# Top-2 mixture-of-experts, state-space mixer, second mixture-of-experts, with layer norms

A Trainium2 kernel in raw Bass, and a series of changes to it. Each change is traced through the code, then its result is given.

The block runs an expert layer, a convolution and state-space mixer, and the expert layer again over 2048 tokens held in `X` as 16 tiles of 128. Each engine has its own program, and counting semaphores alone order them. In `experts(layer)` the Pool engine gathers token rows by indirect DMA, the tensor engine multiplies 39 expert tiles with weights in three rotating buffers, the scalar and vector engines apply bias and ReLU, and the results are scattered back through `YS`. The mixer walks four batches of four chunks, with six projections per batch, and the eight PSUM banks `PS[0]` to `PS[7]` serve many uses in turn. Layer-norm roots after the first expert layer are computed on Pool, and each group of four tiles of `X` is updated in place until the sync engine writes it out.

## The inputs

The reference program's inputs, by name, type and shape:

~~~text
L0_attn_x: float32 [4, 512, 128]
L0_attn_in_proj_w: float32 [772, 128]
L0_attn_conv_w: float32 [512, 4]
L0_attn_conv_b: float32 [512]
L0_attn_dt_bias: float32 [4]
L0_attn_A_log: float32 [4]
L0_attn_D: float32 [4]
L0_attn_norm_w: float32 [256]
L0_attn_out_proj_w: float32 [128, 256]
L0_attn_ln_w: float32 [128]
L0_attn_ln_b: float32 [128]
L0_ffn_Wr: float32 [128, 8]
L0_ffn_br: float32 [8]
L0_ffn_W1: float32 [8, 128, 512]
L0_ffn_b1: float32 [8, 512]
L0_ffn_W2: float32 [8, 512, 128]
L0_ffn_b2: float32 [8, 128]
~~~

## The kernel

This version passes the check below. Parts that the changes do not touch are left out, as marked.

~~~python
import concourse.bass as bass
from concourse import mybir
from contextlib import ExitStack
F32 = mybir.dt.float32
F16 = mybir.dt.float16
BF16 = mybir.dt.bfloat16
I32 = mybir.dt.int32
U32 = mybir.dt.uint32
ALU = mybir.AluOpType
ACT = mybir.ActivationFunctionType
AX = mybir.AxisListType
ds = bass.ds
P = 128
BATCH, SEQ, D = 4, 512, 128
TOK = BATCH * SEQ
NT = TOK // P
NC = SEQ // P
NE, HID, KTOP = 8, 512, 2
HC = HID // P
NG = KTOP * NT
SLOT_TILES = NG + NE - 1
TRIO = 3
SLOTS = KTOP * TOK
DENSE = SLOTS // P
XG_RING, YS_RING = 8, 12
W1W = HID + HC
W2W = HC * D + 1
INNER, STATE, HEADS, HD, TAPS = 256, 128, 4, 64, 4
CONV = INNER + 2 * STATE
IC = INNER // P
VECS = NE * HC + CONV // P + IC + NE
EPS = 1e-5
LEAST_DECAY = -100.0
RSQRT_SEED = float(0x5F3759DF)
ROUND_TO_P = 1.5 * 2.0 ** 30
MID_PAIR = SLOTS // 2
ROOT_INNER = 16.0
assert ROOT_INNER ** 2 == INNER
Z0, DT0, X0 = 0, INNER, INNER + HEADS
WCOLS = 2 * INNER + 2 * STATE + HEADS
# ... lines 41 to 46 left out
    def settle(self):
        self.engine.wait_ge(self.sem, self.n)
    def link(self, instruction):
        self.done(instruction)
        self.settle()
BLOCKS = (2, 3, 0, 1, 4, 5)
def beyond(i, n):
    return not (isinstance(i, int) and i < n)
ARRIVALS = [(t,) for t in range(6)] + [(t, t + 1) for t in range(6, DENSE, 2)]
ARRIVAL_STEP = [t - 2 for t in range(6)] + [4, 5] + [(4 * p + 1) // 3 for p in range(5, DENSE // 2)]
GROUP_OF = [g for g, tiles in enumerate(ARRIVALS) for _ in tiles]
LEAVES = [(t, t + 1) for t in range(0, DENSE - 4, 2)] + [(t,) for t in range(DENSE - 4, DENSE)]
FINAL = ((0, 4), (4, 8), (8, 12), (12, 14), (14, 16))
TURN_AT = (1, 2, 5, 3, 4)
LEAVE_STEP = [tiles[-1] + NE for tiles in LEAVES]
def arrivals_at(step):
    return [g for g, at in enumerate(ARRIVAL_STEP) if at == step]
# ... lines 64 to 69 left out
def macaron_block(nc, x, in_proj_w, conv_w, conv_b, dt_bias, A_log, D_skip, norm_w, out_proj_w,
                  ln_w, ln_b, Wr, br, W1, b1, W2, b2, out):
    ctx = ExitStack()
    with ctx:
        def sb(name, shape, dt=F32):
            return ctx.enter_context(nc.sbuf_tensor(name, shape, dt))
        def sem(name):
            return ctx.enter_context(nc.semaphore(name))
        X = sb("X", [P, NT, D])
        XN = sb("XN", [P, NT, D])
        XNT = sb("XNT", [P, TOK])
# ... lines 81 to 88 left out
        WT = sb("WT", [P, WCOLS])
# ... lines 90 to 158 left out
        XG = sb("XG", [P, XG_RING, D])
# ... lines 160 to 162 left out
        H = [sb(f"H{u}", [P, HC, P]) for u in range(TRIO)]
        YT_all = sb("YT_all", [P, SLOTS + P])
        YS = sb("YS", [P, YS_RING, D])
        Y = YT_all[:, 0:SLOTS].rearrange("p (t k d) -> p t k d", k=KTOP, t=NT)
# ... lines 167 to 185 left out
        S = sb("S", [P, INNER])
# ... lines 187 to 191 left out
        O = sb("O", [P, NT, D + 1])
        res, fin = halves[:, 0, :, :], halves[:, 1, :, :]
        PS = [ctx.enter_context(nc.psum_tensor(f"PS{i}", [P, 512], F32)) for i in range(8)]
        xn_dram = nc.dram_tensor("xn_rows", [TOK, D], F32, kind="Internal").ap()
        y_dram = nc.dram_tensor("y_rows", [SLOTS, D], F32, kind="Internal").ap()
# ... lines 197 to 199 left out
        s_w = sem("s_w")
        s_const = sem("s_const")
        s_iota = sem("s_iota")
        s_prep = sem("s_prep")
        s_w1s = sem("s_w1s")
        s_pool = sem("s_pool")
        s_side = sem("s_side")
        s_dve = sem("s_dve")
        s_act = sem("s_act")
        s_near = sem("s_near")
        s_xf = sem("s_xf")
        s_wrm = sem("s_wrm")
        s_wrc = sem("s_wrc")
        s_var0 = sem("s_var0")
        s_root0 = sem("s_root0")
        s_root1 = sem("s_root1")
        s_root2 = sem("s_root2")
        s_root3 = sem("s_root3")
        s_var2 = sem("s_var2")
# ... lines 219 to 289 left out
        s_oc = sem("s_oc")
        s_lnb = sem("s_lnb")
        block = ctx.enter_context(nc.Block())
        xf = x.rearrange("b s d -> (b s) d").rearrange("(t p) d -> p t d", p=P)
        of = out.rearrange("b s d -> (b s) d").rearrange("(t p) d -> p t d", p=P)
        N_CONST = 10
        QUARTER = NG // 4
        PARTS = (1, 2, 0, 3)
        LOGIT_BANK = (2, 2, 1, 0)
        TURN_BANK = (0, 5, 6, 7, 3)
        LAST_BANK = (1, 2, 4, 0, 0)
        EARLIER = NT - NC
        N_PARAMS = 13 + 2 * IC
        WR, PARAMS, WEIGHTS = 16 * 2, 16 * N_PARAMS, 16 * (1 + NE)
        def wait_xn(engine, g):
            if g in (1, 2):
                engine.wait_ge(s_xn[1], NT + g * NC)
            else:
                engine.wait_ge(s_xn[0], NC * (1 if g == 0 else 2))
        def load_outputs(engine, layer, groups):
            for u in range(YS_RING):
                engine.wait_ge(s_sc[u], 16 * ring_uses(u, YS_RING) * (layer + 1))
            rows = y_dram.rearrange("(p t k) d -> p t k d", t=NT, k=KTOP)
            for g in groups:
                tiles = slice(g * NC, (g + 1) * NC)
                engine.dma_start(Y[:, tiles, :, :].rearrange("p t k d -> p (t k d)"),
                                 rows[:, tiles, :, :].rearrange("p t k d -> p (t k d)")).then_inc(s_yl[g], 16)
        @block.sync
        def _(sp_):
# ... lines 319 to 344 left out
            for layer in range(2):
# ... lines 346 to 348 left out
                for j in range(SLOT_TILES):
                    w = j % TRIO
                    e = sp_.value_load(te_i[0:1, j:j + 1], min_val=0, max_val=NE - 1)
                    if layer * SLOT_TILES + j >= TRIO:
                        sp_.wait_ge(s_ytw, layer * SLOT_TILES + j - TRIO + 1)
                    sp_.dma_start(W2B[w][:], W2S[:, ds(e, 1), :].rearrange("p a d -> p (a d)")).then_inc(s_w2[w], 16)
                load_outputs(sp_, layer, range(BATCH))
            for g in range(BATCH):
                if g < BATCH - 1:
                    sp_.wait_ge(s_comb, 2 + g + 1)
                else:
                    sp_.wait_ge(s_comb_pool, 4)
                sp_.dma_start(of[:, g * NC:(g + 1) * NC, :], X[:, g * NC:(g + 1) * NC, :]).then_inc(s_out, 16)
            sp_.wait_ge(s_out, 16 * BATCH)
        def heads(ap):
            return ap.rearrange("p (h d) -> p h d", h=HEADS)
        def by_chunk(k, q):
            return (decay[:, k, ds(q, 1), :].rearrange("p a h -> p (a h)").unsqueeze(2)
                    .broadcast_to([P, HEADS, HD]))
        @block.gpsimd
        def _(pool):
            g = nc.gpsimd
            st = Steps(pool, s_pool)
            st.done(g.memset(ones[:], 1.0))
# ... lines 373 to 392 left out
            small = dict(allow_small_or_imprecise_dtypes=True)
            g.iota(iota_e[:], pattern=[[1, NE]], base=0, channel_multiplier=0, **small).then_inc(s_const, 1)
            g.iota(iota_t[:], pattern=[[P, NT]], base=0, channel_multiplier=0, **small).then_inc(s_const, 1)
            g.iota(iota_st[:], pattern=[[1, SLOT_TILES]], base=0, channel_multiplier=0, **small).then_inc(s_const, 1)
            g.iota(iota_n[:], pattern=[[-1, P]], base=0, channel_multiplier=0, **small).then_inc(s_const, 1)
            g.iota(pair[:], pattern=[[1, KTOP], [KTOP, NT]], base=-MID_PAIR,
                   channel_multiplier=NG, **small).then_inc(s_const, 1)
            g.iota(iota_a[:], pattern=[[1, DENSE], [0, NG]], base=0, channel_multiplier=0, **small).then_inc(s_iota, 1)
            def experts(layer):
                pool.wait_ge(s_xnd, 16 * BATCH * (layer + 1))
                pool.wait_ge(s_rows, layer + 1)
                for i in range(DENSE):
                    u = i % XG_RING
                    if i >= XG_RING:
                        pool.wait_ge(s_xt, layer * len(ARRIVALS) + GROUP_OF[i - XG_RING] + 1)
                    g.indirect_dma_start(out=XG[:, u, :], out_offset=None, in_=xn_dram,
                                         in_offset=bass.IndirectOffsetOnAxis(ap=rows_in[:, i:i + 1], axis=0)
                                         ).then_inc(s_gath[u], 16)
                for m, tiles in enumerate(LEAVES):
                    pool.wait_ge(s_ysc, layer * len(LEAVES) + m + 1)
                    for i in tiles:
                        u = i % YS_RING
                        g.indirect_dma_start(out=y_dram, in_=YS[:, u, :], in_offset=None,
                                             out_offset=bass.IndirectOffsetOnAxis(ap=rows_out[:, i:i + 1], axis=0)
                                             ).then_inc(s_sc[u], 16)
            def add_output(k, g_, gated):
                xb = X[:, g_ * NC:(g_ + 1) * NC, :]
                pool.wait_ge(s_gated, gated)
                return g.tensor_tensor(xb, xb, (Y1, Y2)[k][:, g_ * NC:(g_ + 1) * NC, :], ALU.add)
            def root(out, square, least, lo, hi):
                st.link(g.tensor_scalar(rv[:, lo:hi], square, least, None, ALU.add))
                return g.tensor_tensor(out[:, lo:hi], rv[:, lo:hi], minus_half[:, lo:hi], ALU.pow)
            def root0(k):
                lo, hi = k * NC, (k + 1) * NC
                pool.wait_ge(s_var0, hi)
                root(rs, mv[:, lo:hi, 1], EPS, lo, hi).then_inc(s_root0, 1)
            def join_first():
                st.link(add_output(0, 1, 1))
                add_output(1, 1, 2).then_inc(s_comb_pool, 1)
                root0(0)
                st.link(add_output(0, 2, 3))
                add_output(1, 2, 4).then_inc(s_comb_pool, 1)
                root0(1)
                pool.wait_ge(s_comb, 2)
                add_output(1, 3, 5).then_inc(s_comb_pool, 1)
                root0(2)
                root0(3)
            def join_last():
                st.link(add_output(0, 3, 6))
                add_output(1, 3, 7).then_inc(s_comb_pool, 1)
            def mixer():
                def segments(q, u):
                    if beyond(q, 2):
                        pool.wait_ge(s_seg, q - 1)
                    g.tensor_tensor(seg_rhs[u][:], upto[:].unsqueeze(1).broadcast_to([P, HEADS, P]),
                                    row(la, q).unsqueeze(2).broadcast_to([P, HEADS, P]), ALU.mult).then_inc(s_segr, 1)
                def mixing(q, u):
                    pool.wait_ge(s_gmm, q + 1)
                    pool.wait_ge(s_es, q + 1)
                    if beyond(q, 2):
                        pool.wait_ge(s_yp, q - 1)
                    g.tensor_tensor(mix[u][:], eseg[u][:], gm[u][:].unsqueeze(1).broadcast_to([P, HEADS, P]),
                                    ALU.mult).then_inc(s_mix, 1)
                def squares(q, u):
                    pool.wait_ge(s_sq, q + 1)
                    g.tensor_tensor(sq[u][:, 0, :], sq[u][:, 0, :], sq[u][:, 1, :], ALU.add).then_inc(s_sqs, 1)
                pool.wait_ge(s_par, PARAMS)
                for k in (2, 3):
                    wait_xn(pool, k)
                for k in range(BATCH):
                    xb = X[:, k * NC:(k + 1) * NC, :]
                    g.tensor_tensor(xb, xb, lnb[:].unsqueeze(1).broadcast_to([P, NC, D]), ALU.add).then_inc(s_lnb, 1)
                def root1(k):
                    lo, hi = FINAL[k]
                    pool.wait_ge(s_oc, hi)
                    root(rs1, O[:, lo:hi, D], INNER * EPS, lo, hi).then_inc(s_root1, 1)
                def root2(k):
                    lo, hi = FINAL[k]
                    pool.wait_ge(s_root1, k + 1)
                    pool.wait_ge(s_var2, hi)
                    root(rs2, mv2[:, lo:hi, 1], EPS, lo, hi).then_inc(s_root2, 1)
                def root3(k, ready):
                    lo, hi = FINAL[k]
                    pool.wait_ge(s_root2, k + 1)
                    pool.wait_ge(s_var3, ready)
                    root(rs, mv[:, lo:hi, 1], EPS, lo, hi).then_inc(s_root3, 1)
                def weigh(k):
                    fb = fin[:, k * NC:(k + 1) * NC, :]
                    pool.wait_ge(s_scaled, k + 1)
                    st.done(g.tensor_tensor(fb, fb, lnw[:].unsqueeze(1).broadcast_to([P, NC, D]), ALU.mult))
                def add_normed(k):
                    xb = X[:, k * NC:(k + 1) * NC, :]
                    pool.wait_ge(s_lnb, BATCH)
                    st.settle()
                    g.tensor_tensor(xb, xb, fin[:, k * NC:(k + 1) * NC, :], ALU.add).then_inc(s_added, 1)
                pool.wait_ge(s_la, 1)
                segments(0, 0)
                segments(1, 1)
                def batch(b, last_batch=False):
                    for c in range(NC):
                        q = b * NC + c
                        u = c % 2
                        if not (last_batch and c >= NC - 2):
                            segments(q + 2, u)
                        if beyond(q, 3):
                            squares(q - 3, 1 - u)
                        if (b, c) == (3, 0):
                            weigh(0)
                            add_normed(0)
                        mixing(q, u)
                        if 0 < c < NC - 1:
                            pool.wait_ge(s_S, b * (NC - 1) + c)
                            g.tensor_tensor(heads(S_kept[:]), heads(S[:]), by_chunk(2, q), ALU.mult).then_inc(s_kept, 1)
                        if (b, c) == (1, 3):
                            root1(0)
                        elif (b, c) == (2, 2):
                            root2(0)
                        elif (b, c) == (2, 3):
                            root1(1)
                        elif (b, c) == (3, 1):
                            root2(1)
                            root3(0, 4)
                        elif (b, c) == (3, 2):
                            weigh(1)
                            add_normed(1)
# ... lines 518 to 533 left out
                root3(2, 16)
            experts(0)
            join_first()
            mixer()
            experts(1)
            join_last()
        @block.tensor
        def _(pe):
            mm = nc.tensor.matmul
            def keep_busy(n):
                for _ in range(n):
                    mm(PS[0][:, 0:P], ones[:], ones[:], start=True, stop=True)
            def turn(n, g, source):
                for c in range(NC):
                    last = nc.tensor.transpose(PS[3 + g][:, c * P:(c + 1) * P], source[:, g * NC + c, :], ident[:])
                last.then_inc(s_lnT, 1)
            def small(n, g, bank, rhs, width):
                pe.wait_ge(s_xnt, BATCH * n + g + 1)
                for t in range(g * NC, (g + 1) * NC):
                    last = mm(bank[:, t * width:(t + 1) * width], XNT[:, t * P:(t + 1) * P], rhs, start=True, stop=True)
                return last
            def logits(n, g):
                last = small(n, g, PS[LOGIT_BANK[g]], WrC[:], NE)
                if g:
                    last.then_inc(s_small, 1)
            def turn_last(k):
                lo, hi = FINAL[k]
                if k < BATCH - 1:
                    pe.wait_ge(s_added, k + 1)
                else:
                    pe.wait_ge(s_xf, hi - EARLIER)
                if k == 0:
                    pe.wait_ge(s_silu, BATCH * 6 - 1)
                for t in range(lo, hi):
                    last = nc.tensor.transpose(PS[TURN_BANK[k]][:, (t - lo) * P:(t - lo + 1) * P], X[:, t, :], ident[:])
                last.then_inc(s_lnT, 1)
            def logits_last(k):
                lo, hi = FINAL[k]
                pe.wait_ge(s_xnt, 2 * BATCH + TURN_AT[k])
                if k == 0:
                    pe.wait_ge(s_silu, BATCH * 6)
                elif k == 2:
                    pe.wait_ge(s_oc, NT)
                for t in range(lo, hi):
                    last = mm(PS[LAST_BANK[k]][:, t * NE:(t + 1) * NE], XNT[:, t * P:(t + 1) * P], WrC[:],
                              start=True, stop=True)
                if k != 3:
                    last.then_inc(s_small, 1)
            def first_logits():
                for g in range(BATCH):
                    pe.wait_ge(s_x[g], 16)
                    turn(0, g, X)
                    if g == 1:
                        pe.wait_ge(s_wr, WR)
                        pe.wait_ge(s_const, 2)
                        mm(PS[1][:, 0:NE], centre[:], WrS[:], start=True, stop=True).then_inc(s_wrm, 1)
                    if g == 2:
                        pe.wait_ge(s_wrc, 1)
                        logits(0, 0)
                        logits(0, 1)
                logits(0, 2)
                logits(0, 3)
            def last_logits():
                logits_last(1)
                keep_busy(14)
                turn_last(3)
                turn_last(4)
                logits_last(3)
                logits_last(4)
                turn_last(2)
                logits_last(2)
            def time_project(besides):
                pe.wait_ge(s_near, 1)
                keep_busy(12)
                for k in range(BATCH):
                    wait_xn(pe, k)
                    turn(1, k, XN)
                    if k == 0:
                        besides(0)
                    last = small(1, k, PS[2], WT[:, DT0:DT0 + HEADS], HEADS)
                    if k < 2:
                        besides(k + 1)
                last.then_inc(s_small, 1)
            def weights():
                pe.wait_ge(s_par, PARAMS)
                for c in range(4):
                    nc.tensor.transpose(PS[6][:, c * P:(c + 1) * P], in_rows[:, c, :], ident[:])
                for c in range(2):
                    nc.tensor.transpose(PS[7][:, c * P:(c + 1) * P], in_rows[:, 4 + c, :], ident[:])
                nc.tensor.transpose(PS[7][:, 256:256 + HEADS], in_rows_dt[:], ident[0:HEADS, 0:HEADS])
                nc.tensor.transpose(PS[7][:, 260:260 + VECS], vec_rows[:], ident[0:VECS, 0:VECS])
                for c in range(IC):
                    last = nc.tensor.transpose(PS[5][:, c * P:(c + 1) * P], out_rows[:, c * P:(c + 1) * P], ident[:])
                last.then_inc(s_prep, 1)
            def experts(layer):
                pe.wait_ge(s_picks, layer + 1)
                mm(PS[4][:, 0:NE * NT], ones_bf[:], picks_bf[:], start=True, stop=True)
                mm(PS[3][:, 0:NE * NT], not_before_bf[:], picks_bf[:], start=True, stop=True).then_inc(s_cnt, 1)
                keep_busy(12)
                pe.wait_ge(s_w1s, 1)
# ... lines 634 to 694 left out
                    if step >= 0:
                        down(step)
                for m in leaves_at(SLOT_TILES - 1) + leaves_at(SLOT_TILES):
                    leave(m)
            def mixer():
                def project(n, m):
                    k = BLOCKS[m]
                    if m == 0 and not beyond(n, 1):
                        pe.wait_ge(s_xnt, BATCH + 1)
                    if m >= 2:
                        pe.wait_ge(s_cv, n * TAPS + (m - 1))
                    elif beyond(n, 1):
                        pe.wait_ge(s_silu, n * 6 - 1 + m)
                    w0 = X0 + k * P if k < TAPS else Z0 + (k - TAPS) * P
                    mm(PS[m % 2][:], WT[:, w0:w0 + P], XNT[:, ds(n * SEQ, SEQ)], start=True,
                       stop=True).then_inc(s_proj, 1)
                def segments(q, u):
                    pe.wait_ge(s_segr, q + 1)
                    if beyond(q, 1):
                        pe.wait_ge(s_es, q)
                    mm(PS[5][:], after[:], seg_rhs[u][:].rearrange("p h t -> p (h t)"), start=True,
                       stop=True).then_inc(s_seg, 1)
                def batch(b, last_batch=False):
                    first = isinstance(b, int) and b == 0
                    def s1(c):
                        q = b * NC + c
                        tile = slice(c * P, (c + 1) * P)
                        if c == 0:
                            pe.wait_ge(s_silu, b * 6 + TAPS)
                        if c >= 2:
                            pe.wait_ge(s_xe, b * (NC - 1) + (c - 1))
                        elif not first:
                            if c:
                                pe.wait_ge(s_xd, q - 1)
                            else:
                                pe.wait_ge(s_xe, b * (NC - 1))
                        bank = PS[2 + c % 2]
                        for i in range(IC):
                            nc.tensor.transpose(bank[:, i * P:(i + 1) * P], conv[i][:, tile], ident[:])
                        mm(bank[:, INNER:INNER + P], conv[2][:, tile], conv[3][:, tile], start=True,
                           stop=True).then_inc(s_tr, 1)
                        if c < NC - 1:
                            if not (first and c == 0):
                                pe.wait_ge(s_bt, b * (NC - 1) + c)
                            if not first and c == 0:
                                pe.wait_ge(s_oc, q - 2)
                            if not first and c == 2:
                                pe.wait_ge(s_oc, q - 3)
                            nc.tensor.transpose(PS[4][:, 2 * P:3 * P], conv[2][:, tile], ident[:]).then_inc(s_trb, 1)
                    def s2(c):
                        q = b * NC + c
                        tile = slice(c * P, (c + 1) * P)
                        u = c % 2
                        if not (first and c == 0):
                            pe.wait_ge(s_yt, q)
                        for i in range(IC):
                            mm(PS[6][:, i * P:(i + 1) * P], conv[i][:, tile], diagD[:, i, :], start=(i == 0),
                               stop=False, skip_group_check=True)
                        pe.wait_ge(s_mix, q + 1)
                        pe.wait_ge(s_xd, q + 1)
                        for h in range(HEADS):
                            last = mm(PS[6][:, h * HD:(h + 1) * HD], mix[u][:, h, :], xdt[u][:, h * HD:(h + 1) * HD],
                                      start=False, stop=True, skip_group_check=True)
# ... lines 758 to 762 left out
                        if c < NC - 1:
# ... lines 764 to 769 left out
                            elif c == 0 and not first:
                                pe.wait_ge(s_y2, q)
                            mm(PS[7][:, INNER:2 * INNER], btok[u][:], xend[u][:], start=True, stop=True).then_inc(s_u, 1)
                    def s3(c):
                        q = b * NC + c
# ... lines 775 to 779 left out
                        for i in range(IC):
                            last = nc.tensor.transpose(PS[7][:, i * P:(i + 1) * P], yt[c % 2][:, i * P:(i + 1) * P], ident[:])
                        last.then_inc(s_yT, 1)
                    if first:
                        pe.wait_ge(s_la, 1)
                        flat = la[:].rearrange("p t h -> p (t h)")
                        for k, m in enumerate((upto, after, ones)):
                            last = mm(PS[3][:, k * NT * HEADS:(k + 1) * NT * HEADS], m[:], flat, start=True, stop=True)
                        last.then_inc(s_dec, 1)
                    s1(0)
                    if first:
                        segments(0, 0)
                    if not last_batch:
                        project(b + 1, 0)
                    if first:
                        segments(1, 1)
                        pe.wait_ge(s_dece, 1)
                    for c in range(NC):
                        if c + 1 < NC:
# ... lines 799 to 818 left out
                def project_out(q, c):
                    pe.wait_ge(s_y2, q + 1)
                    if beyond(q, 1):
                        pe.wait_ge(s_oc, q)
                    for i in range(IC):
                        mm(PS[4][:, 0:D], y2T[:, c, i, :], WoT[:, i, :], start=(i == 0), stop=(i == IC - 1))
                    pe.wait_ge(s_sqs, q + 1)
                    mm(PS[4][:, D:D + 1], sq[c % 2][:, 0, :], ones[:, 0:1], start=True, stop=True).then_inc(s_o, 1)
                time_project(lambda m: project(0, m))
                for m in range(3, TAPS + 2):
                    project(0, m)
                for b in range(BATCH):
                    batch(b, b == BATCH - 1)
                turn_last(1)
                project_out(NT - 2, NC - 2)
                project_out(NT - 1, NC - 1)
            pe.wait_ge(s_pool, 1)
            keep_busy(6)
            pe.wait_ge(s_const, 1)
            first_logits()
# ... lines 839 to 845 left out
        def _(act):
            A = nc.scalar.activation
            st = Steps(act, s_act)
            def apply(n, tiles):
                for t in tiles:
                    A(XN[:, t, :], X[:, t, :], ACT.Identity, bias=shift[:, t:t + 1],
                      scale=rs[:, t:t + 1]).then_inc(s_xn[1], 1)
            def store(n, g):
                act.wait_ge(s_xn[1], (n // 2) * (NT + 2 * NC) + (g + 1) * NC)
                act.dma_start(xn_dram.rearrange("(p t) d -> p t d", p=P)[:, g * NC:(g + 1) * NC, :],
                              XN[:, g * NC:(g + 1) * NC, :]).then_inc(s_xnd, 16)
            def turned(n, g):
                act.wait_ge(s_lnT, BATCH * n + g + 1)
                A(XNT[:, g * SEQ:(g + 1) * SEQ], PS[3 + g][:], ACT.Copy).then_inc(s_xnt, 1)
            def first_logits():
                for g in range(BATCH):
                    turned(0, g)
                    if g == 1:
                        act.wait_ge(s_wrm, 1)
                        A(WrC[:], PS[1][:, 0:NE], ACT.Copy).then_inc(s_wrc, 1)
                act.wait_ge(s_rs, 1)
                for g in range(BATCH):
                    apply(0, range(g * NC, (g + 1) * NC))
                    if g:
                        store(0, g - 1)
                store(0, BATCH - 1)
            def time_project(besides):
                act.wait_ge(s_xnd, 16 * BATCH)
                turned(1, 0)
                besides(0)
                besides(1)
                act.wait_ge(s_rs, 2)
                apply(1, range(NC, 2 * NC))
                turned(1, 1)
                act.wait_ge(s_rs, 3)
                apply(1, range(2 * NC, 3 * NC))
                besides(2)
                turned(1, 2)
                turned(1, 3)
            def turned_last(k):
                lo, hi = FINAL[k]
                act.wait_ge(s_lnT, 2 * BATCH + TURN_AT[k])
                A(XNT[:, lo * P:hi * P], PS[TURN_BANK[k]][:, 0:(hi - lo) * P], ACT.Copy).then_inc(s_xnt, 1)
            def normed(k):
                act.wait_ge(s_nmu, k + 1)
# ... lines 891 to 912 left out
            def weights():
                act.wait_ge(s_prep, 1)
                act.wait_ge(s_par, PARAMS)
                st.done(A(WT[:, Z0:Z0 + INNER], PS[6][:, 0:INNER], ACT.Copy))
                st.done(A(WT[:, X0:X0 + INNER], PS[6][:, INNER:2 * INNER], ACT.Copy))
                st.done(A(WT[:, X0 + INNER:X0 + CONV], PS[7][:, 0:2 * P], ACT.Copy))
                st.done(A(WT[:, DT0:DT0 + HEADS], PS[7][:, 256:256 + HEADS], ACT.Copy))
                st.done(A(W1S[:, :, HID:W1W], PS[7][:, 260:260 + NE * HC].rearrange("p (e c) -> p e c", e=NE), ACT.Copy))
                st.done(A(cb[:], PS[7][:, 260 + NE * HC:260 + NE * HC + TAPS], ACT.Copy))
                st.done(A(nw[:], PS[7][:, 260 + NE * HC + TAPS:260 + NE * HC + TAPS + IC], ACT.Copy, scale=ROOT_INNER))
                st.done(A(W2S[:, :, HC * D:W2W], PS[7][:, 260 + NE * HC + TAPS + IC:260 + VECS].unsqueeze(2), ACT.Copy))
                st.done(A(expA[:], alog[:], ACT.Exp))
                st.settle()
                st.done(A(WoT[:, 0, :], PS[5][:, 0:P], ACT.Copy, scale=nw[:, 0:1]))
                st.settle()
                A(WoT[:, 1, :], PS[5][:, P:2 * P], ACT.Copy, scale=nw[:, 1:2]).then_inc(s_w1s, 1)
            def experts(layer):
                act.wait_ge(s_gd, layer + 1)
                A(ge[:], gd[:], ACT.Exp).then_inc(s_ge, 1)
                act.wait_ge(s_bf, layer + 1)
                for part in (k for k in PARTS if k):
                    own = slice(part * QUARTER, (part + 1) * QUARTER)
                    A(b_wide[:, own, :], b_f[:, own].unsqueeze(2).broadcast_to([P, QUARTER, P]),
                      ACT.Copy).then_inc(s_wide, 1)
                act.wait_ge(s_te, layer + 1)
                act.wait_ge(s_w1s, 1)
                B0, L0 = layer * SLOT_TILES, layer * len(LEAVES)
                act.wait_ge(s_w, WEIGHTS)
                def weights_of(j):
                    w = j % TRIO
                    e = act.value_load(te_i[0:1, j:j + 1], min_val=0, max_val=NE - 1)
                    if B0 + j >= TRIO:
                        act.wait_ge(s_upb, B0 + j - TRIO + 1)
                        act.wait_ge(s_ra, B0 + j - TRIO + 1)
                        act.wait_ge(s_rb, B0 + j - TRIO + 1)
                    A(W1B[w][:], W1S[:, ds(e, 1), :].rearrange("p a h -> p (a h)"), ACT.Copy).then_inc(s_w1, 1)
                def relu(j):
                    w = j % TRIO
                    act.wait_ge(s_upb, B0 + j + 1)
                    act.wait_ge(s_w1, B0 + j + 1)
                    if B0 + j >= TRIO:
                        act.wait_ge(s_y, B0 + j - TRIO + 1)
                    for c in range(2):
                        last = A(H[w][:, 2 + c, :], PS[4 + j % 2][:, c * P:(c + 1) * P], ACT.Relu,
                                 bias=W1B[w][:, HID + 2 + c:HID + 3 + c])
                    last.then_inc(s_rb, 1)
                def copy_out(m):
                    act.wait_ge(s_yo, L0 + m + 1)
                    tiles = LEAVES[m]
                    for i in tiles:
                        u = i % YS_RING
                        if layer * DENSE + i >= YS_RING:
                            act.wait_ge(s_sc[u], 16 * (layer * ring_uses(u, YS_RING) + i // YS_RING))
                    u, n = tiles[0] % YS_RING, len(tiles)
                    A(YS[:, u:u + n, :].rearrange("p t d -> p (t d)"), PS[6][:, 0:n * P],
                      ACT.Copy).then_inc(s_ysc, 1)
                for j in range(TRIO):
                    weights_of(j)
                for step in range(-1, SLOT_TILES):
                    if step + 1 < SLOT_TILES:
                        relu(step + 1)
                    if TRIO <= step + 3 < SLOT_TILES:
                        weights_of(step + 3)
                    if step < SLOT_TILES - 1:
                        for m in leaves_at(step):
                            copy_out(m)
                for m in leaves_at(SLOT_TILES - 1) + leaves_at(SLOT_TILES):
                    copy_out(m)
            def gated(layer, g, k):
                act.wait_ge(s_yl[g], 16 * (layer + 1))
                Yk = (Y1, Y2)[k]
                for t in range(g * NC, (g + 1) * NC):
                    last = A(Yk[:, t, :], Yk[:, t, :], ACT.Copy, scale=gate[:, k, t:t + 1])
                    if t < (g + 1) * NC - 1:
                        st.done(last)
                last.then_inc(s_gated, 1)
            def mixer():
                def tap(n, m):
                    k = BLOCKS[m]
                    act.wait_ge(s_proj, n * 6 + (m + 1))
                    if beyond(n, 1):
                        act.wait_ge(s_silu, n * 6 - 6 + (m + 1))
                    A(acc[m][:], PS[m % 2][:], ACT.Identity, bias=cb[:, k:k + 1],
                      scale=cw[:, k, TAPS - 1:TAPS]).then_inc(s_tap, 1)
                def silu(n, m):
                    if m < TAPS:
                        act.wait_ge(s_cv, n * TAPS + (m + 1))
                        if beyond(n, 1):
                            act.wait_ge(s_yp, n * NC)
                        A(conv[BLOCKS[m]][:], acc[m][:], ACT.Silu).then_inc(s_silu, 1)
                    else:
                        act.wait_ge(s_proj, n * 6 + (m + 1))
                        A(gz[:, m - TAPS, ds(n * NC, NC), :].rearrange("p c t -> p (c t)"), PS[m % 2][:], ACT.Silu).then_inc(s_silu, 1)
                def decays(q, u):
                    act.wait_ge(s_seg, q + 1)
                    if beyond(q, 2):
                        act.wait_ge(s_mix, q - 1)
                    A(eseg[u][:].rearrange("p h t -> p (h t)"), PS[5][:], ACT.Exp).then_inc(s_es, 1)
                def copy_out(q):
                    act.wait_ge(s_o, q + 1)
                    A(row(O, q), PS[4][:, 0:D + 1], ACT.Copy).then_inc(s_oc, 1)
                def load_table(function):
                    A(spare[:], ones[:, 0:1], function).then_inc(s_table, 1)
                def batch(b, last_batch=False):
                    first = isinstance(b, int) and b == 0
                    def copy_b(c):
# ... lines 1019 to 1021 left out
                        elif not first:
                            act.wait_ge(s_u, b * (NC - 1))
                        A(btok[c % 2][:], PS[4][:, 2 * P:3 * P], ACT.Copy).then_inc(s_bt, 1)
                    def squares(c):
                        q = b * NC + c
# ... lines 1027 to 1095 left out
        def _(dve):
# ... lines 1097 to 1101 left out
                def link(instruction):
                    nonlocal k
                    st.done(instruction)
                    if besides:
                        besides(k)
                        k += 1
                    st.settle()
# ... lines 1109 to 1124 left out
            def input_statistics(k):
                if k:
                    dve.wait_ge(s_comb_pool, k)
                else:
                    dve.wait_ge(s_comb, 1)
                for t in range(k * NC, (k + 1) * NC):
                    statistics(X, t)
                side.settle()
                for t in range(k * NC, (k + 1) * NC):
                    v.bn_aggr(mv[:, t, :], stats[:, t, :]).then_inc(s_var0, 1)
# ... lines 1135 to 1143 left out
            def parameters():
                dve.wait_ge(s_par, PARAMS)
                dve.wait_ge(s_w1s, 1)
                for c in range(IC):
                    st.done(v.tensor_scalar(diagD[:, c, :], ident[:], Dch[:, c:c + 1], None, ALU.mult))
                st.settle()
# ... lines 1150 to 1230 left out
            def experts(layer):
                B0, G0 = layer * SLOT_TILES, layer * len(ARRIVALS)
                dve.wait_ge(s_start, layer + 1)
                dve.wait_ge(s_w, WEIGHTS)
                def copy_xt(g):
                    dve.wait_ge(s_xt, G0 + g + 1)
                    lo, n = ARRIVALS[g][0], len(ARRIVALS[g])
                    v.tensor_copy(XT_all[:, lo * P:(lo + n) * P],
                                  PS[0][:, 0:n * P]).then_inc(s_xtc, 1)
                def relu(j):
                    w = j % TRIO
                    dve.wait_ge(s_upa, B0 + j + 1)
                    dve.wait_ge(s_w1, B0 + j + 1)
                    if B0 + j >= TRIO:
                        dve.wait_ge(s_y, B0 + j - TRIO + 1)
                    for c in range(2):
                        last = v.tensor_scalar(H[w][:, c, :], PS[2 + j % 2][:, c * P:(c + 1) * P],
                                               W1B[w][:, HID + c:HID + c + 1], 0.0, ALU.add, ALU.max)
                    last.then_inc(s_ra, 1)
                def add_bias(j):
                    w = j % TRIO
                    start = dve.value_load(start_i[0:1, j:j + 1], min_val=0, max_val=SLOTS)
                    dve.wait_ge(s_y, B0 + j + 1)
                    if B0 + j:
                        dve.wait_ge(s_ytw, B0 + j)
                    v.tensor_scalar(YT_all[:, ds(start, P)], PS[1 + 6 * (j % 2)][:, 0:P], W2B[w][:, HC * D:W2W], None,
                                    ALU.add).then_inc(s_ytw, 1)
                for step in range(-2, SLOT_TILES):
                    if 0 <= step + 1 < SLOT_TILES:
                        relu(step + 1)
                    for g in arrivals_at(step):
                        copy_xt(g)
                    if step >= 0:
                        add_bias(step)
            def combine(layer, g):
                first_choice(layer, g)
                side.settle()
                for t in range(g * NC, (g + 1) * NC):
                    last = add_choice(1, Y2, t)
                last.then_inc(s_comb, 1)
# ... lines 1271 to 1273 left out
            def first_choice(layer, g):
                dve.wait_ge(s_yl[g], 16 * (layer + 1))
                for t in range(g * NC, (g + 1) * NC):
                    side.done(add_choice(0, Y1, t))
            def time_steps(besides, meanwhile):
                def link(instruction):
                    st.done(instruction)
                    besides()
                    st.settle()
# ... lines 1283 to 1375 left out
            def mixer():
# ... lines 1377 to 1394 left out
                def batch(b, last_batch=False):
# ... lines 1396 to 1438 left out
                    def d3(c):
                        q = b * NC + c
                        dve.wait_ge(s_yT, q + 1)
                        if c == 0:
                            dve.wait_ge(s_silu, (b + 1) * 6)
                        if not first:
                            dve.wait_ge(s_o, q - NC + 1)
                        v.tensor_tensor(y2T[:, c, :, :], PS[7][:, 0:INNER].rearrange("p (i t) -> p i t", i=IC),
                                        gz[:, :, ds(q, 1), :].rearrange("p i a t -> p i (a t)"), ALU.mult).then_inc(s_y2, 1)
                    d1(0)
                    for c in range(NC):
# ... lines 1450 to 1497 left out
            for part, (lo, hi) in enumerate(((0, 2 * NC), (2 * NC, EARLIER), (EARLIER, NT))):
                logits(part + 1, 2 - part, lo, hi)
                for t in range(lo, hi):
                    best(t)
                which(lo, hi)
            route(0)
            experts(0)
            parameters()
            combine(0, 0)
            dve.wait_ge(s_comb, 1)
            dve.sem_inc(s_near, 1)
            input_statistics(0)
            first_choice(0, 3)
            side.settle()
            dve.sem_inc(s_comb, 1)
            norm(0)
            input_statistics(1)
            input_statistics(2)
            input_shift(1)
            input_statistics(3)
# ... lines 1518 to 1523 left out
_INS = ["L0_attn_x", "L0_attn_in_proj_w", "L0_attn_conv_w", "L0_attn_conv_b", "L0_attn_dt_bias", "L0_attn_A_log",
        "L0_attn_D", "L0_attn_norm_w", "L0_attn_out_proj_w", "L0_attn_ln_w", "L0_attn_ln_b", "L0_ffn_Wr", "L0_ffn_br",
        "L0_ffn_W1", "L0_ffn_b1", "L0_ffn_W2", "L0_ffn_b2"]
def kernel(**inputs):
# ... lines 1528 to 1533 left out
    for name in _INS:
        a = _np.ascontiguousarray(inputs[name])
        arrays[f"in_{name}"] = a
        args.append(nc.dram_tensor(f"in_{name}", a.shape, _mybir.dt.from_np(a.dtype), kind="ExternalInput").ap())
    out = nc.dram_tensor("out_x", (BATCH, SEQ, D), F32, kind="ExternalOutput").ap()
# ... lines 1539 to 1542 left out
~~~

## The check

Each version is built for the chip and then run in the instruction-level simulator with its race detector on. The run must end, and the outputs must be finite and agree with the reference within bounds. A version can fail by a data race (a PSUM bank conflict among them), a semaphore race, a deadlock, NaN or inf, wrong values, a read of memory that it has not written, or a refusal by the build. The simulator fills memory that was never written with NaN and refuses most reads of bytes that still belong to an earlier tile.

## Change 1, to the kernel above

~~~diff
--- before.py
+++ after.py
@@ -457,9 +457,9 @@
                     pool.wait_ge(s_sq, q + 1)
                     g.tensor_tensor(sq[u][:, 0, :], sq[u][:, 0, :], sq[u][:, 1, :], ALU.add).then_inc(s_sqs, 1)
                 pool.wait_ge(s_par, PARAMS)
-                for k in (2, 3):
-                    wait_xn(pool, k)
-                for k in range(BATCH):
+                def add_bias_ahead(k):
+                    for n in (2, 3):
+                        wait_xn(pool, n)
                     xb = X[:, k * NC:(k + 1) * NC, :]
                     g.tensor_tensor(xb, xb, lnb[:].unsqueeze(1).broadcast_to([P, NC, D]), ALU.add).then_inc(s_lnb, 1)
                 def root1(k):
@@ -503,8 +503,13 @@
                         if 0 < c < NC - 1:
                             pool.wait_ge(s_S, b * (NC - 1) + c)
                             g.tensor_tensor(heads(S_kept[:]), heads(S[:]), by_chunk(2, q), ALU.mult).then_inc(s_kept, 1)
-                        if (b, c) == (1, 3):
+                        if (b, c) == (0, 3):
+                            add_bias_ahead(0)
+                            add_bias_ahead(1)
+                        elif (b, c) == (1, 3):
                             root1(0)
+                            add_bias_ahead(2)
+                            add_bias_ahead(3)
                         elif (b, c) == (2, 2):
                             root2(0)
                         elif (b, c) == (2, 3):
~~~

The additions of `lnb` to `X` move from the start of the Pool engine's `mixer` into `batch`, two groups after chunk (0, 3) and two after (1, 3). Two things are to be checked: whether every read of a group's `X` that needs the value without `lnb` is finished when `add_bias_ahead` rewrites it, and whether all `BATCH` increments of `s_lnb` come before any wait that Pool's later work depends on.

`add_bias_ahead(k)` begins with `for n in (2, 3):` and `wait_xn(pool, n)`, so each of the four additions stands behind `s_xn[1]` >= NT + 2 * NC = 24 and `s_xn[0]` >= 2 * NC = 8. `apply` brings `s_xn[1]` to 24 with 16 tiles for n = 0, then tiles 4 to 7 and 8 to 11, and each increment sits on the activation that reads `X[:, t, :]`. `wait_xn` counts groups 0 and 3 on `s_xn[0]`, four each. The statistics are behind Pool too, since `root0(3)` waited for `s_var0` >= 16. `turn_last(0)` reads `X` only after `s_added` >= 1. Every read of the plain value is finished.

`BATCH` is 4: two increments come at (0, 3) and two at (1, 3). The printed wait, `pool.wait_ge(s_lnb, BATCH)` in `add_normed`, is first reached at (3, 0), later in the same Pool program. In the kernel above, the two `s_xn` conditions stood before `segments(0, 0)`, so their producers need nothing that Pool issues from there on, and all four `root0` calls are in `join_first`. The additions cannot be held up by Pool itself.

Verdict: it passes the check.

Result: the version passed the check.

## Change 2, to the kernel above

~~~diff
--- before.py
+++ after.py
@@ -360,6 +360,10 @@
                     sp_.wait_ge(s_comb_pool, 4)
                 sp_.dma_start(of[:, g * NC:(g + 1) * NC, :], X[:, g * NC:(g + 1) * NC, :]).then_inc(s_out, 16)
             sp_.wait_ge(s_out, 16 * BATCH)
+        def project_bank(n, m):
+            return PS[2 + m] if n == 0 and m >= TAPS else PS[m % 2]
+        def projected(n, m):
+            return (1, 2, 5, 6, 3, 4)[m] if n == 0 else n * 6 + m + 1
         def heads(ap):
             return ap.rearrange("p (h d) -> p h d", h=HEADS)
         def by_chunk(k, q):
@@ -430,6 +434,7 @@
                 st.link(add_output(0, 1, 1))
                 add_output(1, 1, 2).then_inc(s_comb_pool, 1)
                 root0(0)
+                wait_xn(pool, 0)
                 st.link(add_output(0, 2, 3))
                 add_output(1, 2, 4).then_inc(s_comb_pool, 1)
                 root0(1)
~~~

Two helpers, `project_bank` and `projected`, are defined, and Pool's `join_first` gains `wait_xn(pool, 0)` between `root0(0)` and the additions for group 2. Two things are to be checked: whether `s_xn[0]` reaches `NC` without any Pool work that follows the new wait, and whether the two helpers leave every bank and semaphore count in use as it was.

`wait_xn(pool, 0)` asks for `s_xn[0]` >= NC * 1 = 4, the count that the tensor engine also awaits before `turn(1, 0, XN)`. For group 0 the vector engine runs `combine(0, 0)` and `input_statistics(0)`, which raises `s_var0` to 4. `root0(0)`, the Pool call just above the new wait, needs exactly those 4 and raises `s_root0`. The vector engine then runs `first_choice(0, 3)`, its own `dve.sem_inc(s_comb, 1)` and `norm(0)`. `first_choice(0, 3)` needs `s_yl[3]` >= 16, a load that follows scatters issued in `experts(0)`, before `join_first`.

Only after `norm(0)` stands `input_statistics(1)`, whose `s_comb_pool` >= 1 comes from `add_output(1, 1, 2)`, above the wait. The count of 2, raised below the wait, is asked for later still, in `input_statistics(2)`. No circle closes.

`project` still writes `PS[m % 2]`, `silu` still reads `PS[m % 2]`, and `tap` and `silu` still wait for `n * 6 + (m + 1)`. No line calls `project_bank` or `projected`. Every bank and every `s_proj` count stays in force.

Verdict: it passes the check.

Result: the version passed the check.

## Change 3, on top of change 1

~~~diff
--- before.py
+++ after.py
@@ -206,7 +206,6 @@
         s_side = sem("s_side")
         s_dve = sem("s_dve")
         s_act = sem("s_act")
-        s_near = sem("s_near")
         s_xf = sem("s_xf")
         s_wrm = sem("s_wrm")
         s_wrc = sem("s_wrc")
@@ -296,6 +295,7 @@
         QUARTER = NG // 4
         PARTS = (1, 2, 0, 3)
         LOGIT_BANK = (2, 2, 1, 0)
+        NORM_BANK = ((3, 4, 5, 6), (3, 4, 5, 3))
         TURN_BANK = (0, 5, 6, 7, 3)
         LAST_BANK = (1, 2, 4, 0, 0)
         EARLIER = NT - NC
@@ -360,6 +360,8 @@
                     sp_.wait_ge(s_comb_pool, 4)
                 sp_.dma_start(of[:, g * NC:(g + 1) * NC, :], X[:, g * NC:(g + 1) * NC, :]).then_inc(s_out, 16)
             sp_.wait_ge(s_out, 16 * BATCH)
+        def project_bank(n, m):
+            return PS[2 + m] if n == 0 and m >= TAPS else PS[m % 2]
         def heads(ap):
             return ap.rearrange("p (h d) -> p h d", h=HEADS)
         def by_chunk(k, q):
@@ -430,6 +432,7 @@
                 st.link(add_output(0, 1, 1))
                 add_output(1, 1, 2).then_inc(s_comb_pool, 1)
                 root0(0)
+                wait_xn(pool, 0)
                 st.link(add_output(0, 2, 3))
                 add_output(1, 2, 4).then_inc(s_comb_pool, 1)
                 root0(1)
@@ -545,12 +548,12 @@
         @block.tensor
         def _(pe):
             mm = nc.tensor.matmul
-            def keep_busy(n):
+            def keep_busy(n, bank=0):
                 for _ in range(n):
-                    mm(PS[0][:, 0:P], ones[:], ones[:], start=True, stop=True)
+                    mm(PS[bank][:, 0:P], ones[:], ones[:], start=True, stop=True)
             def turn(n, g, source):
                 for c in range(NC):
-                    last = nc.tensor.transpose(PS[3 + g][:, c * P:(c + 1) * P], source[:, g * NC + c, :], ident[:])
+                    last = nc.tensor.transpose(PS[NORM_BANK[n][g]][:, c * P:(c + 1) * P], source[:, g * NC + c, :], ident[:])
                 last.then_inc(s_lnT, 1)
             def small(n, g, bank, rhs, width):
                 pe.wait_ge(s_xnt, BATCH * n + g + 1)
@@ -608,17 +611,25 @@
                 turn_last(2)
                 logits_last(2)
             def time_project(besides):
-                pe.wait_ge(s_near, 1)
-                keep_busy(12)
+                pe.wait_ge(s_yl[0], 16)
+                keep_busy(26)
                 for k in range(BATCH):
                     wait_xn(pe, k)
                     turn(1, k, XN)
+                    if k < 2:
+                        keep_busy(2, 5)
                     if k == 0:
                         besides(0)
-                    last = small(1, k, PS[2], WT[:, DT0:DT0 + HEADS], HEADS)
-                    if k < 2:
-                        besides(k + 1)
-                last.then_inc(s_small, 1)
+                    if k != 2:
+                        small(1, k, PS[2], WT[:, DT0:DT0 + HEADS], HEADS)
+                    if k == 0:
+                        for m in (1, 4, 5):
+                            besides(m)
+                    elif k == 1:
+                        besides(2)
+                small(1, 2, PS[2], WT[:, DT0:DT0 + HEADS], HEADS).then_inc(s_small, 1)
+                besides(3)
+                keep_busy(16, 4)
             def weights():
                 pe.wait_ge(s_par, PARAMS)
                 for c in range(4):
@@ -706,12 +717,12 @@
                     k = BLOCKS[m]
                     if m == 0 and not beyond(n, 1):
                         pe.wait_ge(s_xnt, BATCH + 1)
-                    if m >= 2:
+                    if 2 <= m and (n or m < TAPS):
                         pe.wait_ge(s_cv, n * TAPS + (m - 1))
                     elif beyond(n, 1):
                         pe.wait_ge(s_silu, n * 6 - 1 + m)
                     w0 = X0 + k * P if k < TAPS else Z0 + (k - TAPS) * P
-                    mm(PS[m % 2][:], WT[:, w0:w0 + P], XNT[:, ds(n * SEQ, SEQ)], start=True,
+                    mm(project_bank(n, m)[:], WT[:, w0:w0 + P], XNT[:, ds(n * SEQ, SEQ)], start=True,
                        stop=True).then_inc(s_proj, 1)
                 def segments(q, u):
                     pe.wait_ge(s_segr, q + 1)
@@ -750,7 +761,9 @@
                         q = b * NC + c
                         tile = slice(c * P, (c + 1) * P)
                         u = c % 2
-                        if not (first and c == 0):
+                        if first and c == 0:
+                            pe.wait_ge(s_silu, 6)
+                        else:
                             pe.wait_ge(s_yt, q)
                         for i in range(IC):
                             mm(PS[6][:, i * P:(i + 1) * P], conv[i][:, tile], diagD[:, i, :], start=(i == 0),
@@ -791,6 +804,7 @@
                         for k, m in enumerate((upto, after, ones)):
                             last = mm(PS[3][:, k * NT * HEADS:(k + 1) * NT * HEADS], m[:], flat, start=True, stop=True)
                         last.then_inc(s_dec, 1)
+                        keep_busy(8, 4)
                     s1(0)
                     if first:
                         segments(0, 0)
@@ -830,8 +844,6 @@
                     pe.wait_ge(s_sqs, q + 1)
                     mm(PS[4][:, D:D + 1], sq[c % 2][:, 0, :], ones[:, 0:1], start=True, stop=True).then_inc(s_o, 1)
                 time_project(lambda m: project(0, m))
-                for m in range(3, TAPS + 2):
-                    project(0, m)
                 for b in range(BATCH):
                     batch(b, b == BATCH - 1)
                 turn_last(1)
@@ -861,7 +873,7 @@
                               XN[:, g * NC:(g + 1) * NC, :]).then_inc(s_xnd, 16)
             def turned(n, g):
                 act.wait_ge(s_lnT, BATCH * n + g + 1)
-                A(XNT[:, g * SEQ:(g + 1) * SEQ], PS[3 + g][:], ACT.Copy).then_inc(s_xnt, 1)
+                A(XNT[:, g * SEQ:(g + 1) * SEQ], PS[NORM_BANK[n][g]][:], ACT.Copy).then_inc(s_xnt, 1)
             def first_logits():
                 for g in range(BATCH):
                     turned(0, g)
@@ -1007,7 +1019,8 @@
                         A(conv[BLOCKS[m]][:], acc[m][:], ACT.Silu).then_inc(s_silu, 1)
                     else:
                         act.wait_ge(s_proj, n * 6 + (m + 1))
-                        A(gz[:, m - TAPS, ds(n * NC, NC), :].rearrange("p c t -> p (c t)"), PS[m % 2][:], ACT.Silu).then_inc(s_silu, 1)
+                        A(gz[:, m - TAPS, ds(n * NC, NC), :].rearrange("p c t -> p (c t)"), project_bank(n, m)[:],
+                          ACT.Silu).then_inc(s_silu, 1)
                 def decays(q, u):
                     act.wait_ge(s_seg, q + 1)
                     if beyond(q, 2):
@@ -1509,8 +1522,6 @@
             experts(0)
             parameters()
             combine(0, 0)
-            dve.wait_ge(s_comb, 1)
-            dve.sem_inc(s_near, 1)
             input_statistics(0)
             first_choice(0, 3)
             side.settle()
~~~

The first mixer projections are reordered, blocks 4 and 5 go to `PS[6]` and `PS[7]`, `s_near` gives way to `s_yl[0]`, and filler matmuls use chosen banks. Two things are to be checked: whether each `s_proj` count awaited in `tap` and `silu` implies that its own block has been written, and whether `PS[6]` and `PS[7]` are read by `silu` before `s2` and later matmuls reuse them.

`time_project` now calls `besides` with 0, then 1, 4, 5 at k == 0, then 2 at k == 1, and 3 after the loop. Each `project` adds one to `s_proj`, so blocks 0, 1, 4, 5, 2, 3, numbered by `m`, finish at counts 1 to 6. `silu(0, 4)` and `silu(0, 5)` wait for 5 and 6, above their own 3 and 4. `tap(0, 2)` waits for `n * 6 + (m + 1)` = 3, which block 4 in `PS[6]` supplies, while block 2 is the fifth. It can read `PS[0]` before or during `project(0, 2)`'s write. `tap(0, 3)` has the same fault: it waits for 4 while its block is the sixth. Its threshold is reached after that of `tap(0, 2)`, and its matmul follows too.

`project_bank(0, 4)` is `PS[6]` and `project_bank(0, 5)` is `PS[7]`. The first `s2` waits for `s_silu` >= 6, which includes both reads, before its matmuls into these banks. Later batches use `PS[m % 2]`. This place holds.

A scalar read and a tensor write thus meet in bank 0 with nothing between them, which the Trainium skill's PSUM page names as a collision.

Verdict: it fails with a data race.

Result: the version failed with a data race.

~~~text
PsumBankConflict: PSUM bank conflict (core 0): Activation READ(PS0) and the earlier PE WRITE(PS0) both use PSUM bank 0, partitions 0-31, and nothing orders them: the earlier instruction is PE instruction #536 and engine Activation is only synchronized with PE instructions through #529. Two engines may not access one 2048-byte PSUM bank within the same 32-partition quadrant at the same time, reads included and whether or not their bytes overlap (here partitions 0-127 on PE and 0-127 on Activation): the bank is one single-ported RAM per partition and the hardware does not arbitrate. On trn2 the NEFF runs to completion and NRT reports TRAINIUM_NC_ERROR_TYPE_PSUM_COLLISION (NRT_EXEC_COMPLETED_WITH_ERR, code 1004), a colliding read can return corrupted data and a colliding Activation or DVE write is mostly dropped; measured for every pairing of a PE write, an Activation read or write and a DVE read or write in one block, clean across quadrants and across banks. Order the two with a semaphore wait, or put them on different banks. (neuron-cc's scheduler fences such pairs, in a pass concourse does not run; Tile serializes the accesses to each PSUM bank.)
[cut]
~~~

## Change 4, on top of change 1

~~~diff
--- before.py
+++ after.py
@@ -206,7 +206,6 @@
         s_side = sem("s_side")
         s_dve = sem("s_dve")
         s_act = sem("s_act")
-        s_near = sem("s_near")
         s_xf = sem("s_xf")
         s_wrm = sem("s_wrm")
         s_wrc = sem("s_wrc")
@@ -296,6 +295,7 @@
         QUARTER = NG // 4
         PARTS = (1, 2, 0, 3)
         LOGIT_BANK = (2, 2, 1, 0)
+        NORM_BANK = ((3, 4, 5, 6), (3, 4, 5, 3))
         TURN_BANK = (0, 5, 6, 7, 3)
         LAST_BANK = (1, 2, 4, 0, 0)
         EARLIER = NT - NC
@@ -360,6 +360,8 @@
                     sp_.wait_ge(s_comb_pool, 4)
                 sp_.dma_start(of[:, g * NC:(g + 1) * NC, :], X[:, g * NC:(g + 1) * NC, :]).then_inc(s_out, 16)
             sp_.wait_ge(s_out, 16 * BATCH)
+        def project_bank(n, m):
+            return PS[2 + m] if n == 0 and m >= TAPS else PS[m % 2]
         def heads(ap):
             return ap.rearrange("p (h d) -> p h d", h=HEADS)
         def by_chunk(k, q):
@@ -430,6 +432,7 @@
                 st.link(add_output(0, 1, 1))
                 add_output(1, 1, 2).then_inc(s_comb_pool, 1)
                 root0(0)
+                wait_xn(pool, 0)
                 st.link(add_output(0, 2, 3))
                 add_output(1, 2, 4).then_inc(s_comb_pool, 1)
                 root0(1)
@@ -550,7 +553,7 @@
                     mm(PS[0][:, 0:P], ones[:], ones[:], start=True, stop=True)
             def turn(n, g, source):
                 for c in range(NC):
-                    last = nc.tensor.transpose(PS[3 + g][:, c * P:(c + 1) * P], source[:, g * NC + c, :], ident[:])
+                    last = nc.tensor.transpose(PS[NORM_BANK[n][g]][:, c * P:(c + 1) * P], source[:, g * NC + c, :], ident[:])
                 last.then_inc(s_lnT, 1)
             def small(n, g, bank, rhs, width):
                 pe.wait_ge(s_xnt, BATCH * n + g + 1)
@@ -608,17 +611,25 @@
                 turn_last(2)
                 logits_last(2)
             def time_project(besides):
-                pe.wait_ge(s_near, 1)
-                keep_busy(12)
+                pe.wait_ge(s_yl[0], 16)
+                keep_busy(26)
                 for k in range(BATCH):
                     wait_xn(pe, k)
                     turn(1, k, XN)
+                    if k < 2:
+                        keep_busy(2)
                     if k == 0:
                         besides(0)
-                    last = small(1, k, PS[2], WT[:, DT0:DT0 + HEADS], HEADS)
-                    if k < 2:
-                        besides(k + 1)
-                last.then_inc(s_small, 1)
+                    if k != 2:
+                        small(1, k, PS[2], WT[:, DT0:DT0 + HEADS], HEADS)
+                    if k == 0:
+                        for m in (1, 4, 5):
+                            besides(m)
+                    elif k == 1:
+                        besides(2)
+                small(1, 2, PS[2], WT[:, DT0:DT0 + HEADS], HEADS).then_inc(s_small, 1)
+                besides(3)
+                keep_busy(16)
             def weights():
                 pe.wait_ge(s_par, PARAMS)
                 for c in range(4):
@@ -706,12 +717,12 @@
                     k = BLOCKS[m]
                     if m == 0 and not beyond(n, 1):
                         pe.wait_ge(s_xnt, BATCH + 1)
-                    if m >= 2:
+                    if 2 <= m and (n or m < TAPS):
                         pe.wait_ge(s_cv, n * TAPS + (m - 1))
                     elif beyond(n, 1):
                         pe.wait_ge(s_silu, n * 6 - 1 + m)
                     w0 = X0 + k * P if k < TAPS else Z0 + (k - TAPS) * P
-                    mm(PS[m % 2][:], WT[:, w0:w0 + P], XNT[:, ds(n * SEQ, SEQ)], start=True,
+                    mm(project_bank(n, m)[:], WT[:, w0:w0 + P], XNT[:, ds(n * SEQ, SEQ)], start=True,
                        stop=True).then_inc(s_proj, 1)
                 def segments(q, u):
                     pe.wait_ge(s_segr, q + 1)
@@ -750,7 +761,9 @@
                         q = b * NC + c
                         tile = slice(c * P, (c + 1) * P)
                         u = c % 2
-                        if not (first and c == 0):
+                        if first and c == 0:
+                            pe.wait_ge(s_silu, 6)
+                        else:
                             pe.wait_ge(s_yt, q)
                         for i in range(IC):
                             mm(PS[6][:, i * P:(i + 1) * P], conv[i][:, tile], diagD[:, i, :], start=(i == 0),
@@ -791,6 +804,7 @@
                         for k, m in enumerate((upto, after, ones)):
                             last = mm(PS[3][:, k * NT * HEADS:(k + 1) * NT * HEADS], m[:], flat, start=True, stop=True)
                         last.then_inc(s_dec, 1)
+                        keep_busy(8)
                     s1(0)
                     if first:
                         segments(0, 0)
@@ -830,8 +844,6 @@
                     pe.wait_ge(s_sqs, q + 1)
                     mm(PS[4][:, D:D + 1], sq[c % 2][:, 0, :], ones[:, 0:1], start=True, stop=True).then_inc(s_o, 1)
                 time_project(lambda m: project(0, m))
-                for m in range(3, TAPS + 2):
-                    project(0, m)
                 for b in range(BATCH):
                     batch(b, b == BATCH - 1)
                 turn_last(1)
@@ -861,7 +873,7 @@
                               XN[:, g * NC:(g + 1) * NC, :]).then_inc(s_xnd, 16)
             def turned(n, g):
                 act.wait_ge(s_lnT, BATCH * n + g + 1)
-                A(XNT[:, g * SEQ:(g + 1) * SEQ], PS[3 + g][:], ACT.Copy).then_inc(s_xnt, 1)
+                A(XNT[:, g * SEQ:(g + 1) * SEQ], PS[NORM_BANK[n][g]][:], ACT.Copy).then_inc(s_xnt, 1)
             def first_logits():
                 for g in range(BATCH):
                     turned(0, g)
@@ -1007,7 +1019,8 @@
                         A(conv[BLOCKS[m]][:], acc[m][:], ACT.Silu).then_inc(s_silu, 1)
                     else:
                         act.wait_ge(s_proj, n * 6 + (m + 1))
-                        A(gz[:, m - TAPS, ds(n * NC, NC), :].rearrange("p c t -> p (c t)"), PS[m % 2][:], ACT.Silu).then_inc(s_silu, 1)
+                        A(gz[:, m - TAPS, ds(n * NC, NC), :].rearrange("p c t -> p (c t)"), project_bank(n, m)[:],
+                          ACT.Silu).then_inc(s_silu, 1)
                 def decays(q, u):
                     act.wait_ge(s_seg, q + 1)
                     if beyond(q, 2):
@@ -1509,8 +1522,6 @@
             experts(0)
             parameters()
             combine(0, 0)
-            dve.wait_ge(s_comb, 1)
-            dve.sem_inc(s_near, 1)
             input_statistics(0)
             first_choice(0, 3)
             side.settle()
~~~

The first mixer projections are reordered, blocks 4 and 5 go to `PS[6]` and `PS[7]`, `s_near` gives way to `s_yl[0]`, and more `keep_busy` matmuls run, all in `PS[0]`. Two things are to be checked: whether `tap` has finished reading a projection in `PS[0]` whenever `keep_busy` writes there, and whether each `s_proj` count awaited in `tap` and `silu` implies that its own block has been written.

`project(0, 0)` writes `PS[0]` at k == 0. `tap` takes one coefficient, `cw[:, k, TAPS - 1:TAPS]`, and raises `s_tap`; the bank stays in use until `s_cv` reaches 1, for `project(0, 2)` waits for that before rewriting `PS[0]`. `s_cv` is awaited by the tensor and scalar engines, and by the Trainium skill's PSUM page Pool has no access to PSUM, so the reads between `s_tap` and `s_cv` are the vector engine's. After that projection the tensor engine passes `s_xnt` >= 5 in `small(1, 0, ...)`, still at k == 0, then at k == 1 `s_xn[1]` >= 20 in `wait_xn(pe, 1)`, runs `turn(1, 1, XN)`, and then `keep_busy(2)` writes `PS[0][:, 0:P]`. Neither wait counts `s_cv`, so the filler can write the bank while block 0, numbered by `m`, is being read from it.

The projections run as 0, 1, 4, 5, 2, 3, so `tap(0, 2)`, waiting for `s_proj` >= 3, is released by block 4 although block 2 is the fifth. That is a second fault. It is met later, because `keep_busy(2)` at k == 1 is issued before `besides(2)`. The first conflict is the filler's write over block 0.

Verdict: it fails with a data race.

Result: the version failed with a data race.

~~~text
PsumBankConflict: PSUM bank conflict (core 0): PE WRITE(PS0) and the earlier DVE READ(PS0) both use PSUM bank 0, partitions 0-31, and nothing orders them: the earlier instruction is DVE instruction #306 and engine PE is only synchronized with DVE instructions through #297. Two engines may not access one 2048-byte PSUM bank within the same 32-partition quadrant at the same time, reads included and whether or not their bytes overlap (here partitions 0-127 on DVE and 0-127 on PE): the bank is one single-ported RAM per partition and the hardware does not arbitrate. On trn2 the NEFF runs to completion and NRT reports TRAINIUM_NC_ERROR_TYPE_PSUM_COLLISION (NRT_EXEC_COMPLETED_WITH_ERR, code 1004), a colliding read can return corrupted data and a colliding Activation or DVE write is mostly dropped; measured for every pairing of a PE write, an Activation read or write and a DVE read or write in one block, clean across quadrants and across banks. Order the two with a semaphore wait, or put them on different banks. (neuron-cc's scheduler fences such pairs, in a pass concourse does not run; Tile serializes the accesses to each PSUM bank.)
[cut]
~~~
